# A change to a kernel

A Trainium2 kernel in raw Bass. Each change is traced through the code before it is run; then its result is given, and at the end why.

## The inputs

From the reference program:

~~~python
kernel_name = 'mk_adaln_ffn_d1_seqx_r2_35e75b'
~~~

The reference program's inputs, by name, type and shape:

~~~text
x: float32 [2, 2048, 512]
cond_1024: float32 [2, 512]
L0_cond_Wq: float32 [512, 512]
L0_cond_bq: float32 [512]
L0_cond_Wk: float32 [512, 512]
L0_cond_bk: float32 [512]
L0_cond_Wv: float32 [512, 512]
L0_cond_bv: float32 [512]
L0_cond_Wo: float32 [512, 512]
L0_cond_bo: float32 [512]
L0_ffn_wqkv: float32 [2, 512, 1536]
L0_ffn_q_scale: float32 [2, 64]
L0_ffn_k_scale: float32 [2, 64]
L0_ffn_wo: float32 [2, 512, 512]
L0_ffn_ln_g: float32 [2, 512]
L0_ffn_ln_b: float32 [2, 512]
L0_ffn_w1: float32 [2, 512, 2730]
L0_ffn_b1: float32 [2, 2730]
L0_ffn_w2: float32 [2, 1365, 512]
L0_ffn_b2: float32 [2, 512]
~~~

## The kernel

This version passes the check below. Parts that the changes do not touch are left out, as marked.

~~~python
from contextlib import ExitStack
import numpy as np
import concourse.bass as bass
from concourse import mybir
F32 = mybir.dt.float32
F32R = mybir.dt.float32r
I32 = mybir.dt.int32
ALU = mybir.AluOpType
ACT = mybir.ActivationFunctionType
AX_X = mybir.AxisListType.X
P = 128
QUAD = 4
RSQRT_SEED = float(0x5F3759DF)
MASKED = -1.0e37
START = 1
def rope_tables(n, dim, window):
    half = np.arange(0, dim, 2, dtype=np.float32)
    inv_freq = (np.float32(1.0) / np.power(np.float32(10000.0), half / np.float32(dim))).astype(np.float32)
    t = np.arange(n, dtype=np.float32)
    freqs = t[:, None] * inv_freq[None, :]
    base = (half + np.float32(0.4 * dim)) / np.float32(1.4 * dim)
# ... lines 22 to 34 left out
def adaln_ffn_program(nc, x, cond, wqT, bq, wk, bk, wvT, bv, woT, bo,
                      wqkv, q_scale, k_scale, wo, ln_g, ln_b, w1, b1, w2, b2, out):
    B, N, D = x.shape
    L, _, QKV = wqkv.shape
    HD = q_scale.shape[1]
# ... lines 40 to 42 left out
    CH = 16
    CHD = D // CH
    KT_ = D // P
    PAIRS = INNER // P
    TB = N // P
    TILES = B * TB
    BLOCKS = TILES // QUAD
    BPB = TB // QUAD
    HM = -(-HID // P)
    ROWS = [min(P, HID - m * P) for m in range(HM)]
    WIN = 3
    SLOTS = QUAD + WIN - 1
    HALF = D // 2
    BROWS = N + 1
    SROWS = B * BROWS + QUAD * P + 1
    CW = HALF + CH // 2
    assert HD * 2 == P and D == 4 * P and INNER == 4 * P and TB % QUAD == 0 and CHD * CH == D
# ... lines 60 to 63 left out
    head_of = (np.arange(D).reshape(KT_, P).T[:, :, None] // CHD == np.arange(CH)[None, None, :])
    headmask_dram = nc.inline_tensor(
        np.ascontiguousarray((head_of / np.sqrt(CHD)).astype(np.float32)).reshape(P, KT_ * CH), "headmask_const").ap()
    x_in = nc.dram_tensor("x_layer_in", (SROWS, D), F32).ap()
    x_mid = nc.dram_tensor("x_after_attention", (SROWS, D), F32).ap()
    x_rows = x.rearrange("b n d -> (b n) d")
    out_rows = out.rearrange("b n d -> (b n) d")
    ctx = ExitStack()
    sems = []
    def sem(name):
        sems.append(ctx.enter_context(nc.semaphore(name)))
        return sems[-1]
    def sb_in(stack):
        return lambda name, shape, dt=F32: stack.enter_context(nc.sbuf_tensor(name, shape, dt))
    def pair(sb, name, shape):
        return sb(name + "_hi", shape, F32R), sb(name + "_lo", shape, F32R)
    with ctx:
        sb = sb_in(ctx)
        ident = sb("ident", [P, P])
        f_last_cell = sb("f_last_cell", [P, 1])
        out_tiles = sb("out_tiles", [P, 2, D])
        bank = [ctx.enter_context(nc.psum_tensor(f"bank{i}", [P, 512], F32)) for i in range(2)]
        pt_banks = ctx.enter_context(nc.psum_tensor("bank23", [P, 2, 512], F32))
        bank += [pt_banks[:, 0, :], pt_banks[:, 1, :]]
        bank += [ctx.enter_context(nc.psum_tensor(f"bank{i}", [P, 512], F32)) for i in range(4, 8)]
        with ExitStack() as st:
            s = sb_in(st)
            c_wv = pair(s, "c_wv", [P, KT_, 2, CW])
            c_wo = pair(s, "c_wo", [P, KT_, D])
            c_wq = s("c_wq", [P, KT_, D])
            c_wk = s("c_wk", [P, KT_, D])
            c_wv_raw = s("c_wv_raw", [P, KT_, D])
            c_wo_raw = s("c_wo_raw", [P, KT_, D])
            c_cond = s("c_cond", [P, KT_, B])
            c_bq = s("c_bq", [P, KT_])
            c_bk = s("c_bk", [P, KT_])
            c_bk_wide = s("c_bk_wide", [P, KT_, P])
            c_headmask = s("c_headmask", [P, KT_, CH])
            c_bv = s("c_bv", [P, D])
            c_bo = s("c_bo", [P, D])
            c_qT = s("c_qT", [P, KT_, B])
            c_qblk = s("c_qblk", [P, KT_, B, CH])
            c_A = s("c_A", [P, KT_, B * CH])
            c_c = s("c_c", [P, B * CH])
            c_x = s("c_x", [P, QUAD, D])
            zero = s("zero", [P, D])
            c_xT = pair(s, "c_xT", [P, 2, KT_, P])
            c_att = s("c_att", [P, 2, CH])
            c_tmp = s("c_tmp", [P, 2, D])
            c_ctx = s("c_ctx", [P, 2, D])
            c_ctxT = pair(s, "c_ctxT", [P, 2, KT_, P])
        with ExitStack() as st:
# ... lines 116 to 122 left out
            a_h = s("a_h", [P, QUAD, D])
            a_res = s("a_res", [P, 2, D])
# ... lines 125 to 145 left out
        with ExitStack() as st:
            s = sb_in(st)
            f_h = s("f_h", [P, QUAD, D])
            f_res = s("f_res", [P, QUAD, D])
            f_x = s("f_x", [P, 2, D])
            f_stage1 = s("f_stage1", [P, 2, 2, KT_, P])
            f_stage2 = s("f_stage2", [P, 2, D])
            f_b2 = s("f_b2", [P, D])
            f_b1 = s("f_b1", [P, 2, HM])
            f_ln = s("f_ln", [P, 2, KT_])
            f_stats = s("f_stats", [P, QUAD, 6])
            f_mv = s("f_mv", [P, QUAD, 2])
            f_rs = s("f_rs", [P, 3, QUAD])
            f_w1 = pair(s, "f_w1", [P, KT_, 2 * HID])
            f_w2 = pair(s, "f_w2", [P, HM, D])
            f_hraw = s("f_hraw", [P, 2, QUAD * P])
            f_hT = pair(s, "f_hT", [P, 2, KT_, QUAD * P])
# ... lines 163 to 172 stand in the diff
        c_Ab_lo = sem("c_Ab_lo"); c_xT_mm = sem("c_xT_mm"); c_xT_hi = sem("c_xT_hi"); c_xT_lo = sem("c_xT_lo")
        c_v_mm = sem("c_v_mm"); c_att_add = sem("c_att_add"); c_att_set = sem("c_att_set"); c_v_biased = sem("c_v_biased")
        c_ctx_set = sem("c_ctx_set"); c_ctxT_mm = sem("c_ctxT_mm"); c_ctxT_hi = sem("c_ctxT_hi")
        c_ctxT_lo = sem("c_ctxT_lo"); c_o_mm = sem("c_o_mm"); c_o_set = sem("c_o_set")
        c_stored = [sem(f"c_stored{i}") for i in range(2)]
        a_const_in = sem("a_const_in"); a_scale_in = sem("a_scale_in"); a_rope_in = sem("a_rope_in")
        a_stage_in = [sem(f"a_stage_in{i}") for i in range(2)]
        a_w_hi = sem("a_w_hi"); a_w_lo = sem("a_w_lo"); a_rope_set = sem("a_rope_set"); a_carry_zero = sem("a_carry_zero")
        a_h_in = [sem(f"a_h_in{i}") for i in range(QUAD)]; a_res_in = [sem(f"a_res_in{i}") for i in range(2)]
        a_hT_mm = sem("a_hT_mm"); a_hT_hi = sem("a_hT_hi"); a_hT_lo = sem("a_hT_lo")
        a_q_mm = sem("a_q_mm"); a_k_mm = sem("a_k_mm"); a_v_mm = sem("a_v_mm")
        a_q_copied = sem("a_q_copied"); a_q_squared = sem("a_q_squared")
# ... lines 185 to 217 left out
        def load_shifted(sp, src, dst, row, done):
            sp.dma_start(dst[:, 0:HALF], src[bass.ds(row + 1, P), 0:HALF]).then_inc(done, 16)
            sp.dma_start(dst[:, HALF:D], src[bass.ds(row, P), HALF:D]).then_inc(done, 16)
        def load_shifted_block(eng, src, dst, row, done):
            for half, first in ((slice(0, HALF), row + 1), (slice(HALF, D), row)):
                eng.dma_start(dst[:, :, half], src[bass.ds(first, QUAD * P), half].rearrange("(j p) d -> p j d", p=P))\
# ... lines 224 to 235 left out
        SLOT = {0: 0, 1: 1, 2: 2, 3: 3, 4: 4, 5: 5, T01: 6, 6: 7, T23: 8, 7: 9, 8: 10, 9: 11, 10: 12}
        assert HM == 11 and BLOCKS % 2 == 0
        def pair_of(u, what):
            return 4 + 2 * ((SLOT[what] + u * len(SLOT)) % 2)
        def waits_end(eng):
            eng.sem_inc(waits_over[eng.engine], 1)
        def three_passes(pe, dst, w, m, start, stop):
            pe.matmul(dst, w[0], m[0], start=start, stop=False)
            pe.matmul(dst, w[0], m[1], start=False, stop=False)
            return pe.matmul(dst, w[1], m[0], start=False, stop=stop)
        ctx.enter_context(nc.allow_non_contiguous_dma(reason="small vectors laid along the partitions"))
        block = ctx.enter_context(nc.Block())
# ... lines 248 to 266 stand in the diff
                        sp.dma_start(scratch[b * BROWS:b * BROWS + 1, :], zero[0:1, :]).then_inc(pads_out, 16)
                    for r in range(QUAD):
                        sp.dma_start(scratch[B * BROWS + r * P:B * BROWS + (r + 1) * P, :], zero[:]).then_inc(pads_out, 16)
                    sp.dma_start(scratch[SROWS - 1:SROWS, :], zero[0:1, :]).then_inc(pads_out, 16)
                for b in range(B):
                    for blk in range(0, BPB):
                        tile0 = (b * BPB + blk) * QUAD
                        for j in range(QUAD):
                            sp.wait_ge(c_o_set, START + tile0 + j + 1)
                            sp.dma_start(x_in[bass.ds(b * BROWS + 1 + (blk * QUAD + j) * P, P), :],
                                         out_tiles[:, j % 2, :]).then_inc(c_stored[j % 2], 16)
                            nxt = (b * BPB + blk + 1) if b + 1 < B else (b * BPB) + (blk + 1) % BPB
                            sp.wait_ge(c_xT_mm, START + tile0 + j + 1)
                            sp.dma_start(c_x[:, j, :], x_rows[bass.ds((nxt * QUAD + j) * P, P), :])\
                              .then_inc(c_x_in[j], 16)
                for i in range(2):
                    sp.wait_ge(c_stored[i], START + TILES // 2 * 16)
                for j in range(QUAD):
                    sp.wait_ge(c_x_in[j], START + (BLOCKS + 1) * 16)
                sp.wait_ge(pads_out, START + 16 * 2 * (B + QUAD + 1))
            def attention(l):
# ... lines 288 to 318 left out
                for n, c in enumerate(W_ORDER):
# ... lines 320 to 325 left out
                    if n == 0:
                        sp.dma_start(a_rope[:], rope_dram.rearrange("p (t c d) -> p t c d", t=TB, c=4)).then_inc(a_rope_in, 16)
                        for w, v in ((0, q_scale), (2, k_scale)):
                            row = v[bass.ds(l, 1), :]
                            sp.dma_start(a_qk_scale[:, w, :], row.to_broadcast([P, HD])).then_inc(a_scale_in, 16)
                            sp.dma_start(a_qk_scale[:, w + 1, 0:HD // 2],
                                         row[:, HD // 2:HD].to_broadcast([P, HD // 2])).then_inc(a_scale_in, 16)
                            sp.dma_start(a_qk_scale[:, w + 1, HD // 2:HD],
                                         row[:, 0:HD // 2].to_broadcast([P, HD // 2])).then_inc(a_scale_in, 16)
# ... lines 335 to 356 left out
            def feed(l):
# ... lines 358 to 367 left out
                sp.sem_inc(a_over, 1)
                for w, v in ((0, ln_g), (1, ln_b)):
                    sp.dma_start(f_ln[:, w, :], v[bass.ds(l, 1), :].rearrange("a (k p) -> p (a k)", p=P)).then_inc(f_small_in, 16)
                for m in range(HM):
# ... lines 372 to 379 left out
                    if m == 0:
# ... lines 381 to 388 left out
                        sp.dma_start(f_b2[:], b2[bass.ds(l, 1), :].to_broadcast([P, D])).then_inc(f_small_in, 16)
                for blk in range(0, BLOCKS):
                    n = l * BLOCKS + blk
                    for j in range(QUAD):
                        sp.wait_ge(f_stored[j], START + n * 32)
                        sp.dma_start(f_res[:, j, :], x_mid[bass.ds(row_of(blk, j) + 1, P), :])\
                          .then_inc(f_res_in[j], 16)
                    for j in range(QUAD):
                        sp.wait_ge(f_res_step, START + 2 * (n * QUAD + j - 2 + 1) if j >= 2 else START + 2 * n * QUAD)
                        sp.dma_start(f_x[:, j % 2, :], x_rows[bass.ds((blk * QUAD + j) * P, P), :])\
                          .then_inc(f_x_in[j % 2], 16)
                    for j in range(QUAD):
                        sp.wait_ge(f_out_set, START + n * QUAD + j + 1)
# ... lines 402 to 408 stand in the diff
                feed(l)
            for i in range(QUAD):
                sp.wait_ge(f_stored[i], START + L * (BLOCKS * 32))
            sp.wait_ge(f_h_in, START + L * (BLOCKS + 1) * 32)
        @block.tensor
        def _(pe):
            def transpose_tile(dst, src):
                for k in range(KT_):
# ... lines 417 to 438 stand in the diff
                                   start=(m == 0), stop=(m == KT_ - 1))
                mm.then_inc(c_A_mm, 1)
                for b in range(B):
                    for blk in range(0, BPB):
                        t0 = (b * BPB + blk) * QUAD
                        n0 = b * BPB + blk
                        def x_T(j):
                            pe.wait_ge(c_x_in[j], START + (n0 + 1) * 16)
                            pe.wait_ge(c_xT_lo, START + t0 + j)
                            pe.wait_ge(c_xT_hi, START + t0 + j)
                            transpose_tile(bank[0], c_x[:, j, :]).then_inc(c_xT_mm, 1)
                        def v(j):
                            pe.wait_ge(c_xT_hi, START + t0 + j + 1)
                            pe.wait_ge(c_xT_lo, START + t0 + j + 1)
                            if j < 2:
                                pe.wait_ge(c_ctx_set, START + 2 * t0)
                            else:
                                pe.wait_ge(c_ctx_set, START + 2 * (t0 + j - 1))
                            for half in range(2):
                                for k in range(KT_):
                                    mm = three_passes(pe, bank[2 + 2 * (j % 2) + half][:, 0:CW],
                                                      [c_xT[i][:, j % 2, k, :] for i in range(2)],
                                                      [c_wv[i][:, k, half, :] for i in range(2)],
                                                      k == 0, k == KT_ - 1)
                                mm.then_inc(c_v_mm, 1)
                        def ctx_T(j):
                            pe.wait_ge(c_ctx_set, START + 2 * (t0 + j + 1))
                            pe.wait_ge(c_ctxT_lo, START + t0 + j)
                            pe.wait_ge(c_ctxT_hi, START + t0 + j)
                            transpose_tile(bank[1], c_ctx[:, j % 2, :]).then_inc(c_ctxT_mm, 1)
# ... lines 469 to 474 stand in the diff
                                pe.wait_ge(c_o_set, START + t0 + j - 1)
                            for k in range(KT_):
                                mm = three_passes(pe, bank[6 + j % 2][:],
# ... lines 478 to 488 stand in the diff
                        v(1)
                        ctx_T(0)
                        x_T(3)
                        v(2)
                        ctx_T(1)
                        o(0)
                        v(3)
                        ctx_T(2)
                        o(1)
                        ctx_T(3)
                        o(2)
                        o(3)
            def attention(l):
                G = l * TILES
                turn, work = bank[6], bank[7]
# ... lines 504 to 521 left out
                def project(which, x, done):
# ... lines 523 to 525 left out
                    for k in range(KT_):
                        mm = three_passes(pe, work[:], [a_hT[i][:, x % 2, k, :] for i in range(2)],
                                          [a_w[which][i][:, k, :] for i in range(2)], k == 0, k == KT_ - 1)
                    mm.then_inc(done, 1)
# ... lines 530 to 545 left out
                def project_out(x):
# ... lines 547 to 555 left out
                    for k in range(PAIRS):
                        mm = three_passes(pe, work[:], [a_OT[i][:, k, :] for i in range(2)],
                                          [a_w[3][i][:, k, :] for i in range(2)], k == 0, k == PAIRS - 1)
                    mm.then_inc(a_wo_mm, 1)
                def scores(x, i):
# ... lines 561 to 569 left out
                    for odd in range(2):
                        r = slice(odd * HD, odd * HD + HD)
                        three_passes(pe, bank[odd][:, 0:WIN * P], [a_QT[n][r, x % 2, i, :] for n in range(2)],
                                     [a_KT[n][r, i, j * P:(j + WIN) * P] for n in range(2)], True, True)\
                            .then_inc(a_S_mm, 1)
                def p_T(x, i):
                    pe.wait_ge(a_P_set, START + (G + x) * H + 2 * i + 2)
                    pe.wait_ge(a_PT_lo, START + (G + x) * PAIRS + i)
                    for odd in range(2):
                        for kb in range(WIN):
                            mm = pe.transpose(pt_banks[:, odd, kb * P:(kb + 1) * P],
                                              a_P[:, (2 * i + odd) % 4, kb * P:(kb + 1) * P], ident[:])
                    mm.then_inc(a_PT_mm, 1)
                def pv(x, i):
# ... lines 584 to 589 left out
                    for odd in range(2):
                        h = 2 * i + odd
                        for kb in range(WIN):
                            mm = three_passes(pe, bank[4 + odd][0:HD, i * P:(i + 1) * P],
# ... lines 594 to 596 left out
                    mm.then_inc(a_PV_mm, 1)
# ... lines 598 to 631 left out
            def feed(l):
                def h_T(k, dst):
                    for j in range(QUAD):
                        mm = pe.transpose(dst[:, j * P:(j + 1) * P], f_h[:, j, k * P:(k + 1) * P], ident[:])
                    mm.then_inc(f_hT_mm, 1)
                pe.wait_ge(f_h_normed, START + (l * (BLOCKS + 1) + 1) * QUAD)
                for k in range(KT_):
                    h_T(k, bank[4 + k])
                def one_block(blk, u):
                    n = l * BLOCKS + blk
                    nh = l * FHTS + (blk + 1) * KT_
                    def up(m):
# ... lines 644 to 650 left out
                        for which, dst, done in ((0, pair_of(u, m), f_a_mm), (1, pair_of(u, m) + 1, f_g_mm)):
# ... lines 652 to 654 left out
                            for k in range(KT_):
                                mm = three_passes(pe, bank[dst][0:ROWS[m], :],
                                                  [f_w1[i][:, k, c0:c0 + ROWS[m]] for i in range(2)],
                                                  [f_hT[i][:, u, k, :] for i in range(2)], k == 0, k == KT_ - 1)
                            mm.then_inc(done, 1)
                    def next_h_T(k):
# ... lines 661 to 665 left out
                        h_T(k, bank[pair_of(u, T01 if k == 0 else T23)])
                        h_T(k + 1, bank[pair_of(u, T01 if k == 0 else T23) + 1])
                    def down(m):
# ... lines 669 to 672 left out
                        for j in range(QUAD):
                            if m == 0:
                                pe.wait_ge(f_out_set, START + n * QUAD)
                            mm = three_passes(pe, bank[j][:],
                                              [f_u[i][0:ROWS[m], m % 2, j * P:(j + 1) * P] for i in range(2)],
                                              [f_w2[i][0:ROWS[m], m, :] for i in range(2)], m == 0, m == HM - 1)
                        mm.then_inc(f_w2_mm, 1)
                    for m in range(HM):
                        up(m)
                        if 1 <= m < HM - 1:
                            down(m - 1)
                        if m == 5:
                            next_h_T(0)
                        if m == 6:
                            next_h_T(2)
                    down(HM - 2)
                    down(HM - 1)
# ... lines 690 to 696 stand in the diff
                feed(l)
# ... lines 698 to 703 stand in the diff
                        for half in range(2):
                            cp = act.activation(c_wv[0][:, :, half, 0:HALF],
                                                c_wv_raw[:, :, half * HALF:(half + 1) * HALF], ACT.Copy)
                    else:
                        cp = act.activation(c_wo[0][:], c_wo_raw[:], ACT.Copy)
                    cp.then_inc(c_wvo_hi, 1)
                for b in range(B):
                    act.wait_ge(c_A_set, START + 1)
                    if b > 0:
                        act.wait_ge(c_v_mm, START + 2 * b * TB)
                    for half in range(2):
                        cp = act.activation(c_wv[0][:, :, half, HALF:CW],
                                            c_A[:, :, b * CH + half * (CH // 2):b * CH + (half + 1) * (CH // 2)], ACT.Copy)
                    cp.then_inc(c_Ab_hi, 1)
                    for blk in range(0, BPB):
                        t0 = (b * BPB + blk) * QUAD
                        def x_T(j):
                            act.wait_ge(c_xT_mm, START + t0 + j + 1)
                            act.wait_ge(c_v_mm, START + (2 * (t0 if j < 2 else t0 + j - 1)))
                            act.activation(c_xT[0][:, j % 2, :, :], bank[0][:].rearrange("p (k n) -> p k n", k=KT_),
                                           ACT.Copy).then_inc(c_xT_hi, 1)
                        def ctx_T(j):
                            act.wait_ge(c_ctxT_mm, START + t0 + j + 1)
# ... lines 727 to 733 stand in the diff
                        x_T(3)
                        ctx_T(1)
                        ctx_T(2)
                        ctx_T(3)
            def attention(l):
                G = l * TILES
                quarters = lambda ap: ap.rearrange("p (k n) -> p k n", k=4)
                turn, work = bank[6], bank[7]
                def square(which, x):
                    act.wait_ge((a_q_mm, a_k_mm)[which], START + G + x + 1)
                    act.wait_ge(a_ss_set, START + 2 * (G + x))
                    act.activation(a_sq[:, which, :], work[:], ACT.Square).then_inc((a_q_squared, a_k_squared)[which], 1)
                def q_copy(x):
                    act.wait_ge(a_q_rotated, START + G + x)
                    act.activation(a_qraw[:], work[:], ACT.Copy).then_inc(a_q_copied, 1)
                def k_copy(x):
                    act.wait_ge(a_k_rotated, START + G + x)
                    act.activation(a_kraw[:], work[:], ACT.Copy).then_inc(a_k_copied, 1)
                def h_T(x):
                    act.wait_ge(a_hT_mm, START + G + x + 1)
                    act.activation(a_hT[0][:, x % 2, :, :], quarters(turn[:]), ACT.Copy).then_inc(a_hT_hi, 1)
                def q_T(x):
                    act.wait_ge(a_QT_mm, START + G + x + 1)
                    act.activation(a_QT[0][:, x % 2, :, :], quarters(turn[:]), ACT.Copy).then_inc(a_QT_hi, 1)
                def k_T(x):
                    slot = x % QUAD + WIN - 1
                    act.wait_ge(a_KT_mm, START + G + x + 1)
                    act.activation(a_KT[0][:, :, slot * P:(slot + 1) * P], quarters(turn[:]), ACT.Copy).then_inc(a_KT_hi, 1)
                def value(x):
                    act.wait_ge(a_v_mm, START + G + x + 1)
                    act.activation(a_V[0][:, x % QUAD + WIN - 1, :], work[:], ACT.Copy).then_inc(a_V_hi, 1)
                def o_hi(x):
                    act.wait_ge(a_PV_mm, START + (G + x + 1) * PAIRS)
                    for odd in range(2):
                        act.activation(a_OT[0][odd * HD:odd * HD + HD, :, :], quarters(bank[4 + odd][0:HD, :]), ACT.Copy)\
                           .then_inc(a_O_hi, 1)
                def normalize(x, i):
                    act.wait_ge(a_inv_set, START + (G + x) * PAIRS + i + 1)
                    for h in (2 * i, 2 * i + 1):
                        act.activation(a_P[:, h % 4, :], a_P[:, h % 4, :], ACT.Copy, scale=a_inv[:, x % 2, h:h + 1])\
# ... lines 774 to 780 left out
                def p_T(x, i):
                    act.wait_ge(a_PT_mm, START + (G + x) * PAIRS + i + 1)
                    act.activation(a_PT[0][:], pt_banks[:, :, 0:WIN * P], ACT.Copy).then_inc(a_PT_hi, 1)
                def split(n):
                    act.wait_ge(a_stage_in[n % 2], START + (2 * l + n // 2 + 1) * 16)
                    act.activation(a_w[W_ORDER[n]][0][:], a_stage[n % 2][:], ACT.Copy).then_inc(a_w_hi, 1)
# ... lines 787 to 832 left out
            def feed(l):
                act.wait_ge(a_over, START + l + 1)
                for m in range(SPLIT_BY_ACT):
                    act.wait_ge(f_stage1_in[m % 2], START + (l * ((HM + 1 - m % 2) // 2) + m // 2 + 1) * 32)
                    for side in range(2):
                        act.activation(f_w1[0][:, :, side * HID + m * P:side * HID + m * P + ROWS[m]],
                                       f_stage1[:, m % 2, side, :, 0:ROWS[m]], ACT.Copy).then_inc(f_w1_step, 1)
                    act.wait_ge(f_stage2_in[m % 2], START + (l * ((HM + 1 - m % 2) // 2) + m // 2 + 1) * 16)
                    act.activation(f_w2[0][0:ROWS[m], m, :], f_stage2[0:ROWS[m], m % 2, :], ACT.Copy).then_inc(f_w2_hi, 1)
# ... lines 842 to 844 left out
                for k in range(KT_):
                    act.wait_ge(f_hT_raw, START + l * FHTS + k + 1)
                    act.activation(f_hT[0][:, 0, k, :], f_hraw[:, k % 2, :], ACT.Copy).then_inc(f_hT_hi, 1)
                def one_block(blk, u):
# ... lines 849 to 851 left out
                    def h_T(k):
# ... lines 853 to 855 left out
                        act.activation(f_hT[0][:, 1 - u, k, :], f_hraw[:, k % 2, :], ACT.Copy).then_inc(f_hT_hi, 1)
                    for m in range(HM):
                        act.wait_ge(f_g_mm, START + n * HM + m + 1)
                        act.wait_ge(f_u_raw, START + (n * HM + m - 1 if m >= 2 else n * HM))
                        act.activation(f_gate[0:ROWS[m], m % 2, :], bank[pair_of(u, m) + 1][0:ROWS[m], :], ACT.Gelu,
                                       bias=f_b1[0:ROWS[m], 1, m:m + 1]).then_inc(f_gelu, 1)
                        act.wait_ge(f_u_raw, START + n * HM + m + 1)
                        act.wait_ge(f_w2_mm, START + (n * HM + m - 1 if m >= 2 else n * HM))
                        act.activation(f_u[0][0:ROWS[m], m % 2, :], f_uraw[0:ROWS[m], m % 2, :], ACT.Copy)\
                           .then_inc(f_u_hi, 1)
                        if m == 5:
                            h_T(0)
                            h_T(1)
                        if m == 6:
                            h_T(2)
                            h_T(3)
# ... lines 872 to 878 stand in the diff
                feed(l)
        @block.vector
        def _(dve):
# ... lines 882 to 907 stand in the diff
                    for half in range(2):
                        lo = dve.tensor_tensor(c_wv[1][:, :, half, HALF:CW],
# ... lines 910 to 915 stand in the diff
                            dve.wait_ge(c_xT_hi, START + t0 + j + 1)
                            dve.tensor_tensor(c_xT[1][:, j % 2, :, :], bank[0][:].rearrange("p (k n) -> p k n", k=KT_),
                                              c_xT[0][:, j % 2, :, :], ALU.subtract).then_inc(c_xT_lo, 1)
                        def context(j):
                            dve.wait_ge(c_v_mm, START + 2 * (t0 + j + 1))
                            par = j % 2
                            vb = [bank[2 + 2 * par], bank[3 + 2 * par]]
                            for half in range(2):
                                hs = slice(half * (CH // 2), (half + 1) * (CH // 2))
                                dve.tensor_tensor(c_att[:, par, hs], vb[half][:, HALF:CW],
                                                  c_c[:, b * CH + half * (CH // 2):b * CH + (half + 1) * (CH // 2)],
                                                  ALU.add).then_inc(c_att_add, 1)
                            for half in range(2):
                                cs = slice(half * HALF, (half + 1) * HALF)
                                dve.tensor_tensor(c_tmp[:, par, cs], vb[half][:, 0:HALF], c_bv[:, cs], ALU.add)\
                                   .then_inc(c_v_biased, 1)
                            dve.wait_ge(c_att_add, START + 2 * (t0 + j + 1))
                            dve.tensor_scalar(c_att[:, par, :], c_att[:, par, :], 0.0, 1.0, ALU.max, ALU.min)\
                               .then_inc(c_att_set, 1)
                            dve.wait_ge(c_v_biased, START + 2 * (t0 + j + 1))
                            dve.wait_ge(c_att_set, START + t0 + j + 1)
                            dve.wait_ge(c_ctxT_mm, START + (t0 if j < 2 else t0 + j - 1))
                            dve.tensor_tensor(c_ctx[:, par, :].rearrange("p (h d) -> p h d", h=CH),
                                              c_tmp[:, par, :].rearrange("p (h d) -> p h d", h=CH),
                                              c_att[:, par, :].unsqueeze(2).to_broadcast([P, CH, CHD]), ALU.mult)\
                               .then_inc(c_ctx_set, 2)
                        def ctx_T(j):
                            dve.wait_ge(c_ctxT_hi, START + t0 + j + 1)
                            dve.tensor_tensor(c_ctxT[1][:, j % 2, :, :], bank[1][:].rearrange("p (k n) -> p k n", k=KT_),
                                              c_ctxT[0][:, j % 2, :, :], ALU.subtract).then_inc(c_ctxT_lo, 1)
                        def o(j):
# ... lines 947 to 953 stand in the diff
                        context(1)
                        ctx_T(0)
                        x_T(3)
                        context(2)
                        ctx_T(1)
                        o(0)
                        context(3)
                        ctx_T(2)
                        o(1)
                        ctx_T(3)
                        o(2)
                        o(3)
            def attention(l):
                G = l * TILES
                quarters = lambda ap: ap.rearrange("p (k n) -> p k n", k=4)
                turn, work = bank[6], bank[7]
# ... lines 970 to 974 left out
                def k_norm(x):
# ... lines 976 to 978 left out
                    dve.tensor_tensor(heads, heads, a_rs[:, H:2 * H].unsqueeze(2).to_broadcast([P, H, HD]), ALU.mult)\
                       .then_inc(a_k_normed, 1)
                def h_T(x):
                    dve.wait_ge(a_hT_hi, START + G + x + 1)
                    dve.tensor_tensor(a_hT[1][:, x % 2, :, :], quarters(turn[:]), a_hT[0][:, x % 2, :, :], ALU.subtract)\
                       .then_inc(a_hT_lo, 1)
                def q_T(x):
                    dve.wait_ge(a_QT_hi, START + G + x + 1)
                    dve.tensor_tensor(a_QT[1][:, x % 2, :, :], quarters(turn[:]), a_QT[0][:, x % 2, :, :], ALU.subtract).then_inc(a_QT_lo, 1)
                def k_T(x):
                    slot = x % QUAD + WIN - 1
                    dve.wait_ge(a_KT_hi, START + G + x + 1)
                    dve.tensor_tensor(a_KT[1][:, :, slot * P:(slot + 1) * P], quarters(turn[:]),
                                      a_KT[0][:, :, slot * P:(slot + 1) * P], ALU.subtract).then_inc(a_KT_lo, 1)
                def value(x):
                    slot = x % QUAD + WIN - 1
                    dve.wait_ge(a_V_hi, START + G + x + 1)
                    dve.tensor_tensor(a_V[1][:, slot, :], work[:], a_V[0][:, slot, :], ALU.subtract).then_inc(a_V_lo, 1)
                def mask_max(x, h):
# ... lines 998 to 1006 left out
                    dve.tensor_tensor_reduce(a_S[:, b, :], bank[b][:, 0:WIN * P], a_masks[:, min(x % TB, 2), :],
# ... lines 1008 to 1012 left out
                def p_T(x, i):
                    dve.wait_ge(a_PT_hi, START + (G + x) * PAIRS + i + 1)
                    dve.tensor_tensor(a_PT[1][:], pt_banks[:, :, 0:WIN * P], a_PT[0][:], ALU.subtract).then_inc(a_PT_lo, 1)
                def o_lo(x):
                    for odd in range(2):
                        r = slice(odd * HD, odd * HD + HD)
                        dve.wait_ge(a_O_hi, START + 2 * (G + x) + odd + 1)
                        dve.tensor_tensor(a_OT[1][r, :, :], quarters(bank[4 + odd][0:HD, :]), a_OT[0][r, :, :], ALU.subtract)\
# ... lines 1021 to 1026 left out
                def split(n):
                    dve.wait_ge(a_w_hi, START + 4 * l + n + 1)
                    dve.tensor_tensor(a_w[W_ORDER[n]][1][:], a_stage[n % 2][:], a_w[W_ORDER[n]][0][:], ALU.subtract)\
# ... lines 1030 to 1075 left out
            def feed(l):
# ... lines 1077 to 1102 left out
                def scale(count):
                    for j in range(QUAD):
                        dve.tensor_scalar(f_h[:, j, :], f_h[:, j, :], f_mv[:, j, 0:1], f_rs[:, 1, j:j + 1],
                                          ALU.subtract, ALU.mult).then_inc(f_h_normed, 1)
# ... lines 1107 to 1112 left out
                def h_T_lo(count, k, buf):
                    dve.wait_ge(f_hT_hi, START + count + 1)
                    dve.tensor_tensor(f_hT[1][:, buf, k, :], f_hraw[:, k % 2, :], f_hT[0][:, buf, k, :], ALU.subtract)\
# ... lines 1116 to 1124 left out
                for k in range(KT_):
                    h_T_raw(l * FHTS + k, bank[4 + k], k)
                    h_T_lo(l * FHTS + k, k, 0)
                def one_block(blk, u):
                    n = l * BLOCKS + blk
                    nh = l * FHTS + (blk + 1) * KT_
                    def hidden(m):
# ... lines 1132 to 1134 left out
                        dve.scalar_tensor_tensor(f_uraw[0:ROWS[m], m % 2, :], bank[pair_of(u, m)][0:ROWS[m], :],
# ... lines 1136 to 1138 left out
                        dve.tensor_tensor(f_u[1][0:ROWS[m], m % 2, :], f_uraw[0:ROWS[m], m % 2, :],
                                          f_u[0][0:ROWS[m], m % 2, :], ALU.subtract).then_inc(f_u_lo, 1)
# ... lines 1141 to 1148 left out
                    def result(j):
                        dve.wait_ge(f_w2_mm, START + (n + 1) * HM)
                        dve.wait_ge(f_res_step, START + 2 * (n * QUAD + j + 1))
                        dve.tensor_tensor(f_res[:, j, :], bank[j][:], f_res[:, j, :], ALU.add).then_inc(f_out_set, 1)
                    def next_h_T(k, what):
                        for i in range(2):
                            h_T_raw(nh + k + i, bank[pair_of(u, what) + i], k + i)
# ... lines 1156 to 1163 left out
                        if m == 5:
                            next_h_T(0, T01)
                        if m == 6:
                            next_h_T(2, T23)
                        if m == 7:
                            residual(0)
                            residual(1)
                        if m == 8:
                            residual(2)
                            residual(3)
                    for j in range(QUAD):
                        result(j)
# ... lines 1176 to 1182 stand in the diff
                feed(l)
        @block.gpsimd
        def _(pool):
            def attention(l):
                G = l * TILES
                RS = 14
                halves = lambda a: a.rearrange("p (h t d) -> p h t d", h=H, t=2)
                table = lambda x, c: a_rope[:, x % TB:x % TB + 1, c, :].rearrange("p a (t d) -> p a t d", t=2)\
                    .to_broadcast([P, H, 2, HD // 2])
                def step(k, base, ins):
                    ins.then_inc(a_rs_step, 1)
                    pool.wait_ge(a_rs_step, START + base + k + 1)
# ... lines 1195 to 1233 left out
                pool.tensor_tensor(a_rope[:], a_rope[:], a_qk_scale[:].unsqueeze(1).to_broadcast([P, TB, 4, HD]), ALU.mult)\
# ... lines 1235 to 1245 left out
            def feed(l):
                for m in range(HM):
# ... lines 1248 to 1255 left out
                    for side in range(2):
                        lo = pool.tensor_tensor(wide(1)[:, side], raw[:, side], wide(0)[:, side], ALU.subtract)
                        if side == 0:
                            lo.then_inc(f_w1_hi, 1)
                        else:
                            lo.then_inc(f_w1_lo, 1)
                    pool.wait_ge(f_stage2_in[m % 2], START + (l * ((HM + 1 - m % 2) // 2) + m // 2 + 1) * 16)
                    if m >= SPLIT_BY_ACT:
                        waits_end(pool)
                        pool.tensor_copy(f_w2[0][0:ROWS[m], m, :], f_stage2[0:ROWS[m], m % 2, :]).then_inc(f_w2_hi, 1)
                    pool.wait_ge(f_w2_hi, START + l * HM + m + 1)
                    pool.tensor_tensor(f_w2[1][0:ROWS[m], m, :], f_stage2[0:ROWS[m], m % 2, :], f_w2[0][0:ROWS[m], m, :],
# ... lines 1268 to 1274 stand in the diff
_INS = ["x", "cond_1024", "L0_cond_Wq", "L0_cond_bq", "L0_cond_Wk", "L0_cond_bk", "L0_cond_Wv", "L0_cond_bv",
        "L0_cond_Wo", "L0_cond_bo", "L0_ffn_wqkv", "L0_ffn_q_scale", "L0_ffn_k_scale", "L0_ffn_wo", "L0_ffn_ln_g",
        "L0_ffn_ln_b", "L0_ffn_w1", "L0_ffn_b1", "L0_ffn_w2", "L0_ffn_b2"]
_TRANSPOSED = ("L0_cond_Wq", "L0_cond_Wv", "L0_cond_Wo")
def kernel(**inputs):
    import concourse.bacc as bacc
    from concourse.bass_utils import run_bass_kernel_spmd
    nc = bacc.Bacc("TRN2", target_bir_lowering=False, num_devices=1, dynamic_dma_scratch_size=2048)
    arrays, args = {}, []
    for name in _INS:
        a = np.asarray(inputs[name])
        if name == "cond_1024":
# ... lines 1287 to 1295 left out
~~~

## The check

Each version is built for the chip and then run in the instruction-level simulator with its race detector on. The run must end, and the outputs must be finite and agree with the reference within bounds. A version can fail by a data race, a semaphore race, a deadlock, NaN or inf, wrong values, a read of memory that it has not written, or a refusal by the build. The simulator fills memory that was never written with NaN and refuses most reads of bytes that still belong to an earlier tile.

## Change 1, to the kernel above

~~~diff
--- before.py
+++ after.py
@@ -163,10 +163,9 @@
             f_gate = s("f_gate", [P, 2, QUAD * P])
             f_uraw = s("f_uraw", [P, 2, QUAD * P])
             f_u = pair(s, "f_u", [P, 2, QUAD * P])
-        started = ctx.enter_context(nc.semaphore("started"))
         waits_over = {eng.engine: sem(f"waits_over{i}") for i, eng in enumerate((nc.sync, nc.tensor, nc.vector, nc.gpsimd))}
         ident_in = sem("ident_in"); zero_set = sem("zero_set"); pads_out = sem("pads_out")
-        c_small_in = sem("c_small_in"); c_wq_in = sem("c_wq_in"); c_wk_in = sem("c_wk_in")
+        c_q_in = sem("c_q_in"); c_bk_in = sem("c_bk_in"); c_bias_in = sem("c_bias_in"); c_wq_in = sem("c_wq_in"); c_wk_in = sem("c_wk_in")
         c_wv_in = sem("c_wv_in"); c_wo_in = sem("c_wo_in"); c_x_in = [sem(f"c_x_in{i}") for i in range(QUAD)]
         c_bk_set = sem("c_bk_set"); c_q_mm = sem("c_q_mm"); c_q_set = sem("c_q_set"); c_A_mm = sem("c_A_mm")
         c_A_set = sem("c_A_set"); c_wvo_hi = sem("c_wvo_hi"); c_wvo_lo = sem("c_wvo_lo"); c_Ab_hi = sem("c_Ab_hi")
@@ -248,19 +247,19 @@
         @block.sync
         def _(sp):
             def condition():
+                for k in range(KT_):
+                    sp.dma_start(c_wq[:, k, :], wqT[k * P:(k + 1) * P, :]).then_inc(c_wq_in, 16)
+                    if k == 0:
+                        sp.dma_start(c_cond[:], cond).then_inc(c_q_in, 16)
                 sp.dma_start(ident[:], ident_dram).then_inc(ident_in, 16)
-                for r in range(QUAD):
+                sp.dma_start(c_x[:, 0, :], x_rows[0:P, :]).then_inc(c_x_in[0], 16)
+                sp.dma_start(c_bq[:], bq.rearrange("(k p) -> p k", p=P)).then_inc(c_q_in, 16)
+                sp.dma_start(c_headmask[:], headmask_dram.rearrange("p (k h) -> p k h", k=KT_)).then_inc(c_q_in, 16)
+                sp.dma_start(c_wv_raw[:], wvT.rearrange("(k p) n -> p k n", p=P)).then_inc(c_wv_in, 16)
+                for r in range(1, QUAD):
                     sp.dma_start(c_x[:, r, :], x_rows[r * P:(r + 1) * P, :]).then_inc(c_x_in[r], 16)
-                sp.dma_start(c_wq[:], wqT.rearrange("(k p) n -> p k n", p=P)).then_inc(c_wq_in, 16)
-                sp.dma_start(c_cond[:], cond).then_inc(c_small_in, 16)
-                sp.dma_start(c_bq[:], bq.rearrange("(k p) -> p k", p=P)).then_inc(c_small_in, 16)
-                sp.dma_start(c_bk[:], bk.rearrange("(k p) -> p k", p=P)).then_inc(c_small_in, 16)
-                sp.dma_start(c_headmask[:], headmask_dram.rearrange("p (k h) -> p k h", k=KT_)).then_inc(c_small_in, 16)
-                sp.dma_start(c_wk[:], wk.rearrange("(k p) n -> p k n", p=P)).then_inc(c_wk_in, 16)
-                sp.dma_start(c_wv_raw[:], wvT.rearrange("(k p) n -> p k n", p=P)).then_inc(c_wv_in, 16)
-                sp.dma_start(c_bv[:], bv.unsqueeze(0).to_broadcast([P, D])).then_inc(c_small_in, 16)
-                sp.dma_start(c_bo[:], bo.unsqueeze(0).to_broadcast([P, D])).then_inc(c_small_in, 16)
-                sp.dma_start(c_wo_raw[:], woT.rearrange("(k p) n -> p k n", p=P)).then_inc(c_wo_in, 16)
+                sp.dma_start(c_bv[:], bv.unsqueeze(0).to_broadcast([P, D])).then_inc(c_bias_in, 16)
+                sp.dma_start(c_bo[:], bo.unsqueeze(0).to_broadcast([P, D])).then_inc(c_bias_in, 16)
                 sp.wait_ge(zero_set, START + 1)
                 for scratch in (x_in, x_mid):
                     for b in range(B):
@@ -402,7 +401,6 @@
                         sp.dma_start(x_in[bass.ds(row_of(blk, j) + 1, P), :], f_res[:, j, :]).then_inc(f_stored[j], 16)
                         sp.dma_start(out_rows[bass.ds((blk * QUAD + j) * P, P), :], f_res[:, j, :])\
                           .then_inc(f_stored[j], 16)
-            sp.wait_ge(started, 1)
             condition()
             for l in range(0, L):
                 attention(l)
@@ -417,22 +415,24 @@
                     mm = pe.transpose(dst[:, k * P:(k + 1) * P], src[:, k * P:(k + 1) * P], ident[:])
                 return mm
             def condition():
-                pe.wait_ge(ident_in, START + 16)
-                pe.wait_ge(c_small_in, START + 6 * 16)
-                pe.wait_ge(c_wq_in, START + 16)
+                pe.wait_ge(c_q_in, START + 3 * 16)
+                pe.wait_ge(c_wq_in, START + KT_ * 16)
                 for m in range(KT_):
                     for k in range(KT_):
-                        mm = pe.matmul(bank[0][:, m * B:(m + 1) * B], c_wq[:, k, m * P:(m + 1) * P], c_cond[:, k, :],
+                        mm = pe.matmul(bank[6][:, m * B:(m + 1) * B], c_wq[:, k, m * P:(m + 1) * P], c_cond[:, k, :],
                                        start=(k == 0), stop=(k == KT_ - 1))
                 mm.then_inc(c_q_mm, 1)
+                pe.wait_ge(ident_in, START + 16)
+                pe.wait_ge(c_x_in[0], START + 16)
+                transpose_tile(bank[0], c_x[:, 0, :]).then_inc(c_xT_mm, 1)
                 pe.wait_ge(c_q_set, START + 2)
                 pe.wait_ge(c_wk_in, START + 16)
-                pe.wait_ge(c_bk_set, START + 1)
                 for k in range(KT_):
                     for m in range(KT_):
                         mm = pe.matmul(bank[1][:, k * B * CH:(k + 1) * B * CH], c_wk[:, m, k * P:(k + 1) * P],
                                        c_qblk[:, m, :, :].rearrange("p b h -> p (b h)"),
                                        start=(m == 0), stop=(m == KT_ - 1))
+                pe.wait_ge(c_bk_set, START + 1)
                 for m in range(KT_):
                     mm = pe.matmul(bank[2][:, 0:B * CH], c_bk_wide[:, m, :],
                                    c_qblk[:, m, :, :].rearrange("p b h -> p (b h)"),
@@ -469,6 +469,8 @@
                         def o(j):
                             pe.wait_ge(c_ctxT_hi, START + t0 + j + 1)
                             pe.wait_ge(c_ctxT_lo, START + t0 + j + 1)
+                            pe.wait_ge(c_wvo_hi, START + 2)
+                            pe.wait_ge(c_wvo_lo, START + 2)
                             if j < 2:
                                 pe.wait_ge(c_o_set, START + t0)
                             else:
@@ -478,11 +480,12 @@
                                                   [c_ctxT[i][:, j % 2, k, :] for i in range(2)],
                                                   [c_wo[i][:, k, :] for i in range(2)], k == 0, k == KT_ - 1)
                             mm.then_inc(c_o_mm, 1)
-                        x_T(0)
+                        if t0 > 0:
+                            x_T(0)
                         pe.wait_ge(c_Ab_hi, START + b + 1)
                         pe.wait_ge(c_Ab_lo, START + b + 1)
-                        pe.wait_ge(c_wvo_hi, START + 2)
-                        pe.wait_ge(c_wvo_lo, START + 2)
+                        pe.wait_ge(c_wvo_hi, START + 1)
+                        pe.wait_ge(c_wvo_lo, START + 1)
                         x_T(1)
                         v(0)
                         x_T(2)
@@ -690,7 +693,6 @@
                 for two in range(0, BLOCKS // 2):
                     one_block(two * 2, 0)
                     one_block(two * 2 + 1, 1)
-            pe.wait_ge(started, 1)
             condition()
             for l in range(0, L):
                 attention(l)
@@ -698,6 +700,12 @@
         @block.scalar
         def _(act):
             def condition():
+                act.dma_start(c_wk[:], wk.rearrange("(k p) n -> p k n", p=P)).then_inc(c_wk_in, 16)
+                act.dma_start(c_bk[:], bk.rearrange("(k p) -> p k", p=P)).then_inc(c_bk_in, 16)
+                act.dma_start(c_wo_raw[:], woT.rearrange("(k p) n -> p k n", p=P)).then_inc(c_wo_in, 16)
+                act.wait_ge(c_xT_mm, START + 1)
+                act.activation(c_xT[0][:, 0, :, :], bank[0][:].rearrange("p (k n) -> p k n", k=KT_),
+                               ACT.Copy).then_inc(c_xT_hi, 1)
                 for n, (raw_in, parts) in enumerate(((c_wv_in, None), (c_wo_in, None))):
                     act.wait_ge(raw_in, START + 16)
                     if n == 0:
@@ -727,7 +735,8 @@
                             act.wait_ge(c_o_mm, START + (t0 if j < 2 else t0 + j - 1))
                             act.activation(c_ctxT[0][:, j % 2, :, :], bank[1][:].rearrange("p (k n) -> p k n", k=KT_),
                                            ACT.Copy).then_inc(c_ctxT_hi, 1)
-                        x_T(0)
+                        if t0 > 0:
+                            x_T(0)
                         x_T(1)
                         x_T(2)
                         ctx_T(0)
@@ -872,7 +881,6 @@
                 for two in range(0, BLOCKS // 2):
                     one_block(two * 2, 0)
                     one_block(two * 2 + 1, 1)
-            act.wait_ge(started, 1)
             condition()
             for l in range(0, L):
                 attention(l)
@@ -882,26 +890,26 @@
             def condition():
                 dve.memset(zero[:], 0.0).then_inc(zero_set, 1)
                 dve.memset(f_last_cell[:], -1.0).then_inc(f_last_set, 1)
-                dve.wait_ge(c_small_in, START + 6 * 16)
-                dve.tensor_copy(c_bk_wide[:], c_bk[:].unsqueeze(2).to_broadcast([P, KT_, P])).then_inc(c_bk_set, 1)
+                dve.wait_ge(c_q_in, START + 3 * 16)
                 dve.wait_ge(c_q_mm, START + 1)
-                dve.tensor_tensor(c_qT[:], bank[0][:, 0:KT_ * B].rearrange("p (k b) -> p k b", k=KT_),
+                dve.tensor_tensor(c_qT[:], bank[6][:, 0:KT_ * B].rearrange("p (k b) -> p k b", k=KT_),
                                   c_bq[:].unsqueeze(2).to_broadcast([P, KT_, B]), ALU.add).then_inc(c_q_set, 1)
                 dve.wait_ge(c_q_set, START + 1)
                 dve.tensor_tensor(c_qblk[:], c_headmask[:].unsqueeze(2).to_broadcast([P, KT_, B, CH]),
                                   c_qT[:].unsqueeze(3).to_broadcast([P, KT_, B, CH]), ALU.mult).then_inc(c_q_set, 1)
+                dve.wait_ge(c_bk_in, START + 16)
+                dve.tensor_copy(c_bk_wide[:], c_bk[:].unsqueeze(2).to_broadcast([P, KT_, P])).then_inc(c_bk_set, 1)
+                dve.wait_ge(c_xT_hi, START + 1)
+                dve.tensor_tensor(c_xT[1][:, 0, :, :], bank[0][:].rearrange("p (k n) -> p k n", k=KT_),
+                                  c_xT[0][:, 0, :, :], ALU.subtract).then_inc(c_xT_lo, 1)
+                dve.wait_ge(c_wvo_hi, START + 1)
+                for half in range(2):
+                    lo = dve.tensor_tensor(c_wv[1][:, :, half, 0:HALF], c_wv_raw[:, :, half * HALF:(half + 1) * HALF],
+                                           c_wv[0][:, :, half, 0:HALF], ALU.subtract)
+                lo.then_inc(c_wvo_lo, 1)
                 dve.wait_ge(c_A_mm, START + 1)
                 dve.tensor_copy(c_A[:], bank[1][:, 0:KT_ * B * CH].rearrange("p (k n) -> p k n", k=KT_))
                 dve.tensor_copy(c_c[:], bank[2][:, 0:B * CH]).then_inc(c_A_set, 1)
-                for n in range(2):
-                    dve.wait_ge(c_wvo_hi, START + n + 1)
-                    if n == 0:
-                        for half in range(2):
-                            lo = dve.tensor_tensor(c_wv[1][:, :, half, 0:HALF], c_wv_raw[:, :, half * HALF:(half + 1) * HALF],
-                                                   c_wv[0][:, :, half, 0:HALF], ALU.subtract)
-                    else:
-                        lo = dve.tensor_tensor(c_wo[1][:], c_wo_raw[:], c_wo[0][:], ALU.subtract)
-                    lo.then_inc(c_wvo_lo, 1)
                 dve.wait_ge(c_A_set, START + 1)
                 for b in range(B):
                     dve.wait_ge(c_Ab_hi, START + b + 1)
@@ -910,6 +918,10 @@
                                                c_A[:, :, b * CH + half * (CH // 2):b * CH + (half + 1) * (CH // 2)],
                                                c_wv[0][:, :, half, HALF:CW], ALU.subtract)
                     lo.then_inc(c_Ab_lo, 1)
+                    if b == 0:
+                        dve.wait_ge(c_wvo_hi, START + 2)
+                        dve.tensor_tensor(c_wo[1][:], c_wo_raw[:], c_wo[0][:], ALU.subtract).then_inc(c_wvo_lo, 1)
+                        dve.wait_ge(c_bias_in, START + 2 * 16)
                     for blk in range(0, BPB):
                         t0 = (b * BPB + blk) * QUAD
                         def x_T(j):
@@ -947,7 +959,8 @@
                             dve.wait_ge(c_o_mm, START + t0 + j + 1)
                             dve.wait_ge(c_stored[j % 2], START + (t0 // 2 + j // 2) * 16)
                             dve.tensor_tensor(out_tiles[:, j % 2, :], bank[6 + j % 2][:], c_bo[:], ALU.add).then_inc(c_o_set, 1)
-                        x_T(0)
+                        if t0 > 0:
+                            x_T(0)
                         x_T(1)
                         context(0)
                         x_T(2)
@@ -1176,7 +1189,6 @@
                 for two in range(0, BLOCKS // 2):
                     one_block(two * 2, 0)
                     one_block(two * 2 + 1, 1)
-            dve.wait_ge(started, 1)
             condition()
             for l in range(0, L):
                 attention(l)
@@ -1268,7 +1280,6 @@
                                        ALU.subtract).then_inc(f_w2_lo, 1)
             for s in sems:
                 pool.sem_inc(s, START)
-            pool.sem_inc(started, 1)
             for l in range(0, L):
                 attention(l)
                 feed(l)
~~~

### Trace

1. The hunks, in order.
   - Hunk 1 drops `started` and replaces `c_small_in` with `c_q_in`, `c_bk_in` and `c_bias_in`.
   - Hunk 2 (SP) splits `c_wq` into KT_ DMAs, reorders the loads, and moves `c_wk`, `c_bk` and `c_wo_raw` off SP.
   - Hunks 3, 6, 9, 13 and 14 remove the `started` waits and the pool's `sem_inc(started, 1)`.
   - Hunk 4 (PE) puts the q matmuls in `bank[6]`, adds an early transpose of `c_x[:, 0, :]` into `bank[0]`, and moves the `c_bk_set` wait later.
   - Hunk 5 (PE) moves the second `c_wvo` count into `o(j)` and skips `x_T(0)` at t0 = 0.
   - Hunks 7 and 8 (ACT) add three DMAs and an early `c_xT[0]` copy, and skip `x_T(0)`.
   - Hunks 10 to 12 (DVE) reorder `c_bk_wide`, add an early `c_xT[1]`, and move the two lo splits and the bias wait.

2. Counts of the new load semaphores, with the pool's START = 1 included. `c_q_in` gets cond, bq and headmask: 1 + 48 = 49, and both PE and DVE wait for `START + 3 * 16` = 49. `c_wq_in` gets four DMAs: 1 + 64 = 65, against `START + KT_ * 16` = 65 with KT_ = 4. `c_bias_in` reaches 33 and is waited at 33. `c_bk_in`, `c_wk_in` and `c_wo_in` have one DMA each and are waited at 17. Every wait is for the total, so no partial DMA count can meet it. The Trainium skill's DMA page warns about two DMAs sharing a semaphore below the full count; that does not arise here.

3. Do the new loads fill the buffers that are read? `c_wq[:, k, :]` takes `wqT[k*P:(k+1)*P, :]`, [128, 512] on both sides, the slice that the former rearranged DMA gave. `c_headmask` and `c_bq` are covered by `c_q_in` before DVE uses them, and `c_cond` before PE does. `c_bk` is covered by `c_bk_in` before the `c_bk_wide` copy. ACT may issue plain DMAs, since it is one of the HWDGE issuers.

4. PSUM at the start. The q groups write `bank[6]` columns 0 to 4B-1, and each m group closes before the next opens. DVE reads the bank after `c_q_mm` reaches 2. Could `o(0)` overwrite it early? `o(0)` waits on `c_ctxT_lo`, which DVE increments long after its `c_qT` read. The early transpose goes to `bank[0]`, while the A matmuls use banks 1 and 2, so ACT and DVE reading `bank[0]` do not meet PE there. The next writer of `bank[0]` is `x_T(1)`, which waits for `c_xT_lo` and `c_xT_hi` at START + 1 = 2, each met only after the early ACT copy and DVE subtract. `ctx_T` reuses `bank[1]` and `v(0)` reuses `bank[2]` after `c_Ab_lo`, which follows `c_A_set`. These close.

5. First trip, b = 0, blk = 0: the early transpose makes `c_xT_mm` 2. ACT waits for 2, copies, and makes `c_xT_hi` 2; DVE waits for 2 and makes `c_xT_lo` 2. The loop's `x_T(0)` is skipped by `if t0 > 0` on all three engines. `x_T(1)` brings `c_xT_mm` to 3, where ACT waits `START + 0 + 1 + 1` = 3. At t0 = 4, `x_T(0)` waits for `START + 4` on hi and lo, which four tiles supply. The last trip keeps the same totals, because exactly one call was replaced by one early call. SP's reload of `c_x[:, 0, :]` waits for `c_xT_mm` at 2, after the transpose has read it.

6. Split weights. `v(0)` waits for `c_wvo_hi` and `c_wvo_lo` at 2, which cover `c_wv`, and for `c_Ab` for the extra columns. PE reads `c_wo` only in `o(j)`, after both reach 3. DVE's second split comes after `lo.then_inc(c_Ab_lo, 1)` at b = 0 and waits for `c_wvo_hi` at 3. `c_bv` and `c_bo` are used after `c_bias_in` is 33.

7. Is there a cycle? PE waits for loads, q, ident and x, then `c_q_set`; DVE supplies that from `c_q_mm`. DVE's `c_bk_set` comes before its wait on `c_xT_hi`. ACT's early copy needs only `c_xT_mm`, which PE gives before its `c_q_set` wait. DVE then waits for `c_A_mm`, which needs `c_wk` and `c_bk_set`, both free by then. ACT waits for `c_wo_in` and then `c_A_set`; neither depends on ACT's later work. No cycle.

8. Removing `started`: the pool's `pool.sem_inc(s, START)` is now unordered with the first increments. Since the pool adds at most 1, a wait for START + n needs at least n of the real increments, so no wait opens early; and the pool waits on nothing in that loop, so none stays shut. But can different increments meet one wait? `c_wvo_hi` at 2 could be pool plus the first ACT increment, or two ACT increments.

9. ACT's first `c_wvo_hi` increment follows its wait `c_xT_mm` ≥ 2. PE's second `c_xT_mm` increment needs `c_xT_lo` ≥ 2, which follows that very ACT copy, so 2 can only be PE's one plus the pool's one. The pool goes through `sems` in creation order, and `c_wvo_hi` is created before `c_xT_mm`. The pool's increment of `c_wvo_hi` is therefore ordered first. `c_wvo_lo` follows the same way through DVE's `c_xT_hi` wait.

10. `c_v_mm` at START + 0 = 1, by ACT in `x_T(1)`: PE's first increment follows `pe.wait_ge(c_ctx_set, START + 2 * t0)`, value 1. DVE's `c_ctx_set` increment depends on that `v(0)`, so only the pool can meet it, and `c_v_mm` is created earlier. `c_ctxT_*` and `c_o_mm` close likewise through the START + 0 waits on `c_ctxT_lo` and `c_o_set`, and the first store through `c_stored`. `c_q_set` at 2 has just the pool and the first DVE increment, as the second DVE one follows the wait.

11. Attention's semaphores, such as `a_w_hi` with several ACT increments and a DVE wait at START + 1, come later in the list. Whether a START + 0 wait on a later semaphore orders the pool before them lies in SP's left-out attention lines. By count none opens early, and a whole condition phase lies between.

12. Reuse of c_ memory by attention: SP still waits for all `c_stored`, `c_x_in` and `pads_out`. The stored outputs depend on every `o`, hence on the moved splits and loads.

13. Weighing: the data paths, counts and banks close. The riskiest change is the lost `started` barrier; `act.wait_ge(c_xT_mm, START + 1)` together with the creation order closes the nearest case, and attention's start is the remaining doubt, as a semaphore race. The forecast is a pass.

Verdict before the run: it passes the check (chance of passing: 63 in 100).

### Result

The version passed the check.

## Why change 1 passed

A near version failed with a semaphore race:

~~~text
SemaphoreRace: PE (I-1499) waits for semaphore $110 c_wq_in >= 17, which can be met by Pool (I-39964) (incremented it to 17) and also by SP (I-56) (incremented it to 65): on hardware the wait may pass after either.
~~~

From that version to this one:

~~~diff
--- before.py
+++ after.py
@@ -417,6 +417,5 @@
             def condition():
                 pe.wait_ge(c_q_in, START + 3 * 16)
-                for k in range(KT_):
-                    pe.wait_ge(c_wq_in, START + (k + 1) * 16)
+                pe.wait_ge(c_wq_in, START + KT_ * 16)
                 for m in range(KT_):
                     for k in range(KT_):
~~~

The weakest place is a wait that Pool's start-up increment can now meet, because `sp.wait_ge(started, 1)`, its counterparts on PE, ACT and DVE, and `pool.sem_inc(started, 1)` are gone while Pool still runs `pool.sem_inc(s, START)` on every semaphore in `sems`. `c_wq_in` also became four DMAs.

`pe.wait_ge(c_wq_in, START + KT_ * 16)` keeps it right. It waits for 1 + 4 × 16 = 65, the sum of Pool's increment and all four DMAs, so it passes only after all of them, whichever comes last. The near version waited in a loop for 17, 33, 49 and 65. Its message names the first: `c_wq_in >= 17`, met by Pool bringing the count to 17 and also by SP I-56, which brought it to 65. Its last wait was still 65 before any matmul, so the refusal concerns the intermediate waits.

The rule comes from the message: different sets of increments must not be able to meet one wait, unless each increment that the wait does not count is ordered after the wait or after the increments that it counts. The Trainium skill's DMA page adds that with several DMAs in flight on one semaphore only the full count shows that all data landed.

Waits below the total need an order instead. ACT reaches its first `c_wvo_hi` increment only after `c_xT_mm` is 2, and `for s in sems` increments `c_wvo_hi` before `c_xT_mm`.

On a chip. No chip run of this version is shown, and a pass in the simulator leaves that open.

The trace in hindsight. The forecast was right. Step 2 decided it for the loads (`c_wq_in` waited at its total, 65); steps 8 to 10 did so for Pool's unordered increments. Step 1 is false on numbering: "Hunks 3, 6, 9, 13 and 14 remove the `started` waits"; the diff has 15 hunks, and those lines stand in 3, 7, 10, 14 and 15. The later hunk numbers there shift as well: "Hunk 5 (PE)" covers 5 and 6, "Hunks 7 and 8 (ACT)" are 8 and 9, "Hunks 10 to 12 (DVE)" are 11 to 13. Step 11 rested on left-out attention lines; the pass settles that doubt for the simulator only.

To carry over. When a start barrier is removed and one load becomes several DMAs on one semaphore, check that each wait asks for the sum of all increments, the initial one included, or that each increment it does not count is ordered after it or after the increments it counts.
